# A change to a kernel

A Trainium2 kernel in Tile. Each change is traced through the code before it is run; then its result is given, and at the end why.

## The inputs

From the reference program:

~~~python
kernel_name = 'mk_adaln_d1_jaxref_r4_bd4b18'
~~~

The reference program's inputs, by name, type and shape:

~~~text
L0_attn_x: float32 [8, 1024, 256]
L0_attn_A: float32 [256, 256]
L0_attn_B: float32 [256, 256]
L0_attn_C: float32 [256, 256]
L0_attn_gamma: float32 [256]
L0_attn_beta: float32 [256]
L0_ffn_wf: float32 [256, 256]
L0_ffn_uf: float32 [256, 256]
L0_ffn_bf: float32 [256]
L0_ffn_wi: float32 [256, 256]
L0_ffn_ui: float32 [256, 256]
L0_ffn_bi: float32 [256]
L0_ffn_wc: float32 [256, 256]
L0_ffn_uc: float32 [256, 256]
L0_ffn_bc: float32 [256]
L0_ffn_wo: float32 [256, 256]
L0_ffn_uo: float32 [256, 256]
L0_ffn_bo: float32 [256]
L0_ffn_in_c: float32 [256]
L0_c: float32 [8, 256]
L0_wmod: float32 [256, 1536]
~~~

## The kernel

This version passes the check below.

~~~python
from collections import deque
from contextlib import ExitStack
import concourse.bass as bass
import concourse.tile as tile
from concourse import mybir
from concourse.masks import make_identity
from concourse._compat import with_exitstack
F32 = mybir.dt.float32
I32 = mybir.dt.int32
AF = mybir.ActivationFunctionType
ALU = mybir.AluOpType
AX = mybir.AxisListType
PSUM = bass.MemoryType.PSUM
DRAM = bass.MemoryType.DRAM
P = 128
NB = 8
S = 1024
D = 256
KC = D // P
J = 16
L = S // J
WARM = 56
UNIT = 8
GROUP = 16
NGROUP = L // GROUP
TOL = 2.0 ** -20
EPS = 1e-5
FLOOR = 0.25
@with_exitstack
def adaln_kernel(
    ctx: ExitStack,
    tc: tile.TileContext,
    x: bass.AP,
    A: bass.AP,
    B: bass.AP,
    C: bass.AP,
    gamma: bass.AP,
    beta: bass.AP,
    wf: bass.AP,
    uf: bass.AP,
    bf: bass.AP,
    wi: bass.AP,
    ui: bass.AP,
    bi: bass.AP,
    wc: bass.AP,
    uc: bass.AP,
    bc: bass.AP,
    wo: bass.AP,
    uo: bass.AP,
    bo: bass.AP,
    in_c: bass.AP,
    c: bass.AP,
    wmod: bass.AP,
    out: bass.AP,
):
    nc = tc.nc
    ctx.enter_context(tc.manual_schedule())
    const = ctx.enter_context(tc.tile_pool(name="const", bufs=1))
    big = ctx.enter_context(tc.tile_pool(name="big", bufs=1))
    ld = ctx.enter_context(tc.tile_pool(name="ld", bufs=6))
    late = ctx.enter_context(tc.tile_pool(name="late", bufs=1))
    gates_p = ctx.enter_context(tc.tile_pool(name="gates_p", bufs=5))
    cpool = ctx.enter_context(tc.tile_pool(name="cpool", bufs=2))
    small = ctx.enter_context(tc.tile_pool(name="small", bufs=3))
    dram = ctx.enter_context(tc.tile_pool(name="dram", bufs=1, space=DRAM))
    psum = ctx.enter_context(tc.tile_pool(name="psum", bufs=3, space=PSUM))
    def bank(shape, name, tag="mm", bufs=3):
        n = 1
        for v in shape[1:]:
            n *= v
        t = psum.tile([P, 512], F32, tag=tag, name=name, bufs=bufs)[: shape[0], :n]
        if len(shape) == 3:
            t = t.rearrange("p (a b) -> p a b", a=shape[1])
        return t
    def rec_bank(wide=False):
        return bank([P, KC, NB * J], "rec", *(("mm", 3) if wide else ("rec", 2)))
    def load_tile(name):
        return ld.tile([P, 2, D], F32, tag="ld", name=name)
    T = big.tile([P, KC, NB, L * J], F32, name="T")
    H = big.tile([P, KC, NB, L * J], F32, name="H")
    E = big.tile([P, KC, NB, J + 1], F32, name="E")
    def at_step(s):
        return slice(s * J, (s + 1) * J)
    ident = const.tile([P, P], F32, name="ident")
    make_identity(nc, ident)
    mhalf = const.tile([P, 4], F32, name="mhalf")
    nc.gpsimd.memset(mhalf, -0.5)
    ones = const.tile([P, 1], F32, name="ones")
    nc.gpsimd.memset(ones, 1.0)
    nc.gpsimd.memset(E, 0.0)
    wT = {n: const.tile([P, KC, D], F32, name=f"{n}T") for n in
          ("A", "B", "C", "wf", "uf", "wi", "ui", "wc", "uc", "wo", "uo")}
    bias = {n: const.tile([P, KC], F32, name=f"{n}_col") for n in ("bf", "bi", "bc", "in_c")}
    first = {n: const.tile([P, KC], F32, name=f"{n}_first") for n in ("bf", "bi", "bc")}
    bo_bc = const.tile([P, D], F32, name="bo_bc")
    mods = const.tile([P, 4, NB], F32, name="mods")
    gg = const.tile([P, NB, D], F32, name="gg")
    gbeta = const.tile([P, NB, D], F32, name="gbeta")
    gb = const.tile([P, NB, D], F32, name="gb")
    scT = const.tile([P, KC, NB], F32, name="scT")
    scR = const.tile([P, KC, P], F32, name="scR")
    rows = dram.tile([3, NB * D], F32, name="rows")
    h1_rows = dram.tile([NB, S, D], F32, name="h1_rows")
    def unit_rows(t, b, u):
        return t[b].rearrange("(j s) d -> s j d", j=J)[u * UNIT : (u + 1) * UNIT]
    def by_step(t):
        return t.rearrange("b (j s) d -> (b j) s d", j=J)
    def x_place(u):
        spots = {2: (0, 2), 3: (0, 3), 4: (1, 3)}
        if u in (0, 1):
            return [gates_p.tile([P, 2, D], F32, tag="gate", name=f"x{u}") for _ in range(4)]
        if u in spots:
            k, pair = spots[u]
            t = H[:, k, :, pair * 2 * P : (pair + 1) * 2 * P]
        else:
            t = {5: gg, 6: gbeta, 7: gb}[u]
        return [t[:, :4, :], t[:, 4:, :]]
    def load_mod(col, queue):
        w = load_tile(f"wm_{col}")
        queue.dma_start(w, wmod[:, col * D : (col + 1) * D].rearrange("(k p) j -> p k j", p=P))
        return w
    def load_weight(src, name, queue):
        w = load_tile(f"{name}_nat")
        queue.dma_start(w, src.rearrange("(o p) i -> p o i", p=P))
        return w
    def silu_c():
        pair = load_tile("c_sb")
        c_sb, sig = pair[:NB, 0, :], pair[:NB, 1, :]
        nc.scalar.dma_start(c_sb, c)
        return c_sb, sig
    def silu_t(c_sb, sig):
        nc.scalar.activation(sig, c_sb, AF.Sigmoid)
        nc.vector.tensor_tensor(sig, c_sb, sig, ALU.mult)
        ps = bank([P, KC, NB], "scT_ps")
        for k in range(KC):
            nc.tensor.transpose(ps[:, k, :], sig[:, k * P : (k + 1) * P], ident[:NB, :NB])
        nc.scalar.copy(scT, ps)
        nc.vector.tensor_copy(
            scR.rearrange("p k (b j) -> p k b j", b=NB),
            ps.unsqueeze(3).to_broadcast([P, KC, NB, J]),
        )
    def mod_rows(w, i):
        ps = bank([P, D], f"row_ps_{i}", "gate")
        for k in range(KC):
            nc.tensor.matmul(ps, scR[:, k, :], w[:, k, :], start=(k == 0), stop=(k == KC - 1))
        if i == 0:
            nc.scalar.copy(row_mod[:, 0, :], ps)
        else:
            nc.scalar.add(row_mod[:, 1, :], ps, 1.0)
    def mod_cols(w, i, j0):
        ps = bank([P, 2, NB], f"mod_ps_{i}", "gate")
        for o in range(KC):
            for k in range(KC):
                nc.tensor.matmul(
                    ps[:, o, :], w[:, k, o * P : (o + 1) * P], scT[:, k, :],
                    start=(k == 0), stop=(k == KC - 1),
                )
            yield 4
        dst = mods[:, j0 + 2 * i : j0 + 2 * i + 2, :]
        if i == 0:
            nc.scalar.copy(dst, ps)
        else:
            nc.scalar.add(dst, ps, 1.0)
    def gate_rows(wa, wb, gm):
        ps = bank([NB, 2, D], "gate_ps", "gate")
        for g, w in enumerate((wa, wb)):
            for k in range(KC):
                nc.tensor.matmul(
                    ps[:, g, :], scT[:, k, :], w[:, k, :], start=(k == 0), stop=(k == KC - 1)
                )
        sgn, mag = load_tile("sgn")[:NB, :, :], load_tile("mag")[:NB, :, :]
        nc.vector.tensor_scalar(sgn, ps, 0.0, 2.0, ALU.is_ge, ALU.mult)
        nc.vector.tensor_scalar(sgn, sgn, -1.0, None, ALU.add)
        yield
        nc.vector.tensor_tensor(mag, sgn, ps, ALU.mult)
        yield
        nc.vector.scalar_tensor_tensor(mag, mag, FLOOR, sgn, ALU.max, ALU.mult)
        yield
        for i in range(2):
            nc.vector.tensor_tensor(sgn[:, i, :], mag[:, 0, :], gm[:, i, :], ALU.mult)
        for i, src in enumerate((sgn[:, 0, :], sgn[:, 1, :], mag[:, 1, :])):
            nc.sync.dma_start(rows[i].rearrange("(b d) -> b d", b=NB), src)
    def spread(i):
        dst = (gbeta, gg, gb)[i]
        nc.sync.dma_start(dst.rearrange("p b d -> p (b d)"), rows[(1, 0, 2)[i]].partition_broadcast(P))
    def transposed(name, w, tag, copy=None):
        ps = bank([P, KC, D], f"{name}_ps", tag)
        for k in range(KC):
            for o in range(KC):
                nc.tensor.transpose(
                    ps[:, k, o * P : (o + 1) * P], w[:, o, k * P : (k + 1) * P], ident
                )
            yield 2
        (copy or nc.scalar.copy)(wT[name], ps)
    def whole(parts):
        for _ in parts:
            pass
    def first_bias():
        for n, w in (("bf", "uf"), ("bi", "ui"), ("bc", "uc")):
            ps = bank([P, KC], f"{n}_ps", "gate")
            for m in range(KC):
                for k in range(KC):
                    nc.tensor.matmul(
                        ps[:, m : m + 1], wT[w][:, k, m * P : (m + 1) * P],
                        bias["in_c"][:, k : k + 1], start=(k == 0), stop=(k == KC - 1),
                    )
            for m in range(KC):
                nc.scalar.activation(
                    first[n][:, m : m + 1], ps[:, m : m + 1], AF.Identity,
                    bias=bias[n][:, m : m + 1],
                )
            yield 8
    def stats(dst, src, tag):
        st = small.tile([P, 6], F32, tag=f"st{tag}", name=f"st{tag}")
        nc.vector.bn_stats(st, src)
        nc.vector.bn_aggr(dst, st)
    def rstd_of(mv, n, tag):
        v = small.tile([P, n], F32, tag=f"v{tag}", name=f"v{tag}")
        nc.vector.tensor_scalar(v, mv[:, :, 1], EPS, None, ALU.add)
        r = small.tile([P, n], F32, tag=f"r{tag}", name=f"r{tag}")
        nc.gpsimd.tensor_tensor(r, v, mhalf[:, :n], ALU.pow)
        return r
    class FirstNorm:
        def __init__(self, keep=False):
            self.keep, self.tiles, self.ends, self.known, self.tp = keep, [], {}, {}, {}
        def load(self, s0, t):
            n = t.shape[1]
            nc.sync.dma_start(t, by_step(x)[:, s0 : s0 + n, :])
            self.tiles += [(s0 + q, t[:, q, :]) for q in range(n)]
            if self.keep:
                self.ends[s0 + n - 1] = (s0, t)
        def load_unit(self, u):
            for i, t in enumerate(x_place(u)):
                self.load(u * UNIT + i * t.shape[1], t)
        def measure(self, i):
            if i >= len(self.tiles):
                return
            n = 2 if i < 4 else 4
            if i % n == 0:
                self.mv = small.tile([P, 4, 2], F32, tag="mv1", name="mv1")[:, :n, :]
            stats(self.mv[:, i % n, :], self.tiles[i][1], "1")
            if i % n == n - 1:
                r = rstd_of(self.mv, n, "1")
                for q in range(n):
                    self.known[i - i % n + q] = (self.mv[:, q, 0:1], r[:, q : q + 1])
        def shift(self, i):
            if i >= len(self.tiles):
                return
            row, (m, r) = self.tiles[i][1], self.known.pop(i)
            nc.vector.scalar_tensor_tensor(
                row, row, m, row_mod[:, 1, :], ALU.subtract, ALU.mult
            )
            nc.vector.scalar_tensor_tensor(row, row, r, row_mod[:, 0, :], ALU.mult, ALU.add)
            if self.tiles[i][0] in self.ends:
                s0, t = self.ends[self.tiles[i][0]]
                nc.sync.dma_start(by_step(h1_rows)[:, s0 : s0 + t.shape[1], :], t)
        def turn(self, i):
            if i >= len(self.tiles):
                return
            tp = self.tp[i] = bank([P, KC, P], "tp1", "gate")
            for k in range(KC):
                nc.tensor.transpose(
                    tp[:, k, :], self.tiles[i][1][:, k * P : (k + 1) * P], ident
                )
        def place(self, i):
            if i in self.tp:
                nc.scalar.copy(T[:, :, :, at_step(self.tiles[i][0])], split(self.tp.pop(i)))
    def seed_b(s, wide=False):
        ps = rec_bank(wide)
        for k in range(KC):
            for m in range(KC):
                nc.tensor.matmul(
                    ps[:, m, :], wT["B"][:, k, m * P : (m + 1) * P], T[:, k, :, at_step(s)],
                    start=(k == 0 and m == 0), stop=False, skip_group_check=True,
                )
        return ps
    def seed_h(s):
        ps = rec_bank()
        nc.scalar.copy(split(ps), H[:, :, :, at_step(s)])
        return ps
    def split(ps):
        return ps.rearrange("p k (b j) -> p k b j", b=NB)
    def keep_b(ps, s):
        nc.scalar.copy(H[:, :, :, at_step(s)], split(ps))
    def add_a(ps, src):
        for k in range(KC):
            for m in range(KC):
                nc.tensor.matmul(
                    ps[:, m, :], wT["A"][:, k, m * P : (m + 1) * P], src[:, k, :, :],
                    start=False, stop=(k == KC - 1), skip_group_check=True,
                )
    starts, ends = E[:, :, :, 0:J], E[:, :, :, 1 : J + 1]
    class Sweep:
        def __init__(self, keep, direct=0):
            self.keep, self.direct, self.src, self.ps = keep, direct, starts, {}
        def seed(self, s):
            if s < L and s not in self.ps:
                self.ps[s] = seed_b(s) if s < self.direct else seed_h(s)
        def step(self, s):
            ps = self.ps.pop(s)
            add_a(ps, self.src)
            self.seed(s + 1)
            if self.keep:
                dst = H[:, :, :, at_step(s)]
            elif s == L - 1:
                dst = ends
            else:
                dst = split(load_tile("h")[:, :, : NB * J])
            nc.scalar.activation(dst, split(ps), AF.Tanh)
            self.src = dst
    class Behind:
        def __init__(self):
            self.xt, self.py, self.r3, self.po, self.pre, self.o = {}, {}, {}, {}, {}, {}
            self.ct, self.ut, self.h1 = {}, {}, {}
        def at(self, i):
            g, b = divmod(i, NB)
            return g, b, slice(g * 2 * P, (g + 1) * 2 * P)
        def load(self, i):
            g, b, _ = self.at(i)
            for name, to, src in (("xt", self.xt, x), ("h1", self.h1, h1_rows)):
                t = to[i] = load_tile(name)
                for q in range(2):
                    nc.sync.dma_start(t[:, q, :], unit_rows(src, b, 2 * g + q))
        def add_beta(self, i):
            g, b, _ = self.at(i)
            nc.gpsimd.tensor_tensor(
                self.xt[i], self.xt[i],
                gbeta[:, b, :].unsqueeze(1).to_broadcast([P, 2, D]), ALU.add,
            )
        def project(self, i, quads=(0, 1)):
            g, b, _ = self.at(i)
            if 0 in quads:
                self.py[i] = bank([P, 2, D], "py")
            py = self.py[i]
            for q in quads:
                cq = slice((2 * g + q) * P, (2 * g + q + 1) * P)
                for k in range(KC):
                    nc.tensor.matmul(
                        py[:, q, :], H[:, k, b, cq], wT["C"][:, k, :],
                        start=(k == 0), stop=(k == KC - 1),
                    )
        def norms(self, i, between=None):
            g, b, cols = self.at(i)
            py, xt, h1 = self.py.pop(i), self.xt.pop(i), self.h1.pop(i)
            nc.vector.tensor_tensor(py, py, h1, ALU.add)
            mv = small.tile([P, 2, 2], F32, tag="mv2", name="mv2")
            for q in range(2):
                stats(mv[:, q, :], py[:, q, :], "2")
            r = rstd_of(mv, 2, "2")
            for q in range(2):
                nc.vector.scalar_tensor_tensor(
                    T[:, q, b, cols], py[:, q, :], mv[:, q, 0:1], gg[:, b, :],
                    ALU.subtract, ALU.mult,
                )
            mv3 = small.tile([P, 2, 2], F32, tag="mv3", name="mv3")
            for q in range(2):
                nc.vector.scalar_tensor_tensor(
                    H[:, q, b, cols], T[:, q, b, cols], r[:, q : q + 1], xt[:, q, :],
                    ALU.mult, ALU.add,
                )
                stats(mv3[:, q, :], H[:, q, b, cols], "3")
            r3 = rstd_of(mv3, 2, "3")
            if between is not None:
                between()
            nmr = small.tile([P, 2], F32, tag="nmr", name="nmr")
            for q in range(2):
                nc.vector.tensor_scalar(
                    nmr[:, q : q + 1], mv3[:, q, 0:1], r3[:, q : q + 1], -1.0, ALU.mult, ALU.mult
                )
            self.r3[i] = (nmr, r3)
        def second_rows(self, i):
            g, b, cols = self.at(i)
            nmr, r3 = self.r3.pop(i)
            for q in range(2):
                nc.scalar.activation(
                    T[:, q, b, cols], H[:, q, b, cols], AF.Identity,
                    bias=nmr[:, q : q + 1], scale=r3[:, q : q + 1],
                )
        def second(self, i):
            g, b, cols = self.at(i)
            tp = bank([P, KC, 2 * P], "tp2")
            for q in range(2):
                for k in range(KC):
                    nc.tensor.transpose(
                        tp[:, k, q * P : (q + 1) * P],
                        T[:, q, b, g * 2 * P + k * P : g * 2 * P + (k + 1) * P], ident,
                    )
            for k in range(KC):
                nc.scalar.activation(
                    T[:, k, b, cols], tp[:, k, :], AF.Identity,
                    bias=mods[:, k, b : b + 1], scale=mods[:, 2 + k, b : b + 1],
                )
        names = (("i", "wi", "ui", "bi", AF.Sigmoid), ("g", "wc", "uc", "bc", AF.Tanh),
                 ("f", "wf", "uf", "bf", AF.Sigmoid))
        def gates_x(self, i):
            g, b, cols = self.at(i)
            for n, w, u, bs, func in self.names:
                pre = self.pre[i, n] = bank([P, KC, 2 * P], f"p{n}", "gate")
                for m in range(KC):
                    for k in range(KC):
                        nc.tensor.matmul(
                            pre[:, m, :], wT[w][:, k, m * P : (m + 1) * P], T[:, k, b, cols],
                            start=(m == 0 and k == 0), stop=(b == 0 and k == KC - 1),
                            skip_group_check=True,
                        )
        def gates_c(self, i):
            g, b, cols = self.at(i)
            if b == 0:
                self.ct[g] = cpool.tile([P, KC, 2 * P], F32, tag="c", name="ct")
            ct, act = self.ct[g], {}
            for n, w, u, bs, func in self.names:
                pre = self.pre.pop((i, n))
                if b > 0:
                    for m in range(KC):
                        for k in range(KC):
                            nc.tensor.matmul(
                                pre[:, m, :], wT[u][:, k, m * P : (m + 1) * P], ct[:, k, :],
                                start=False, stop=True, skip_group_check=True,
                            )
                act[n] = gates_p.tile([P, KC, 2 * P], F32, tag="gate", name=f"g{n}")
                col = (first if b == 0 else bias)[bs]
                for m in range(KC):
                    nc.scalar.activation(
                        act[n][:, m, :], pre[:, m, :], func, bias=col[:, m : m + 1]
                    )
            nc.gpsimd.tensor_tensor(act["i"], act["i"], act["g"], ALU.mult)
            if b == 0:
                for m in range(KC):
                    nc.vector.scalar_tensor_tensor(
                        ct[:, m, :], act["f"][:, m, :], bias["in_c"][:, m : m + 1],
                        act["i"][:, m, :], ALU.mult, ALU.add,
                    )
            else:
                nc.vector.tensor_tensor(act["f"], act["f"], ct, ALU.mult)
                nc.vector.tensor_tensor(ct, act["f"], act["i"], ALU.add)
        def last_c(self, g):
            ct = self.ct.pop(g)
            pu = bank([P, 2, D], "pu")
            for q in range(2):
                for k in range(KC):
                    nc.tensor.matmul(
                        pu[:, q, :], ct[:, k, q * P : (q + 1) * P], wT["uo"][:, k, :],
                        start=(k == 0), stop=(k == KC - 1),
                    )
            ut = self.ut[g] = late.tile([P, 2, D], F32, tag="ut", name="ut")
            nc.vector.tensor_tensor(ut, pu, bo_bc.unsqueeze(1).to_broadcast([P, 2, D]), ALU.add)
        def out_mm(self, i, tag="mm", split=False):
            g, b, cols = self.at(i)
            po = None
            for q in range(2):
                cq = slice((2 * g + q) * P, (2 * g + q + 1) * P)
                if po is None or split:
                    po = bank([P, 2, D], "po", tag if q == 0 else "mm")
                self.po[i, q] = po
                for k in range(KC):
                    nc.tensor.matmul(
                        po[:, q, :], T[:, k, b, cq], wT["wo"][:, k, :],
                        start=(k == 0), stop=(k == KC - 1),
                    )
        def out_add(self, i):
            g, b, cols = self.at(i)
            po = [self.po.pop((i, q)) for q in range(2)]
            o = self.o[i] = load_tile("o")
            for q in range(2) if po[0] is not po[1] else [slice(0, 2)]:
                src = po[0] if po[0] is po[1] else po[q]
                nc.vector.tensor_tensor(o[:, q], src[:, q], self.ut[g][:, q], ALU.add)
                nc.scalar.activation(o[:, q], o[:, q], AF.Tanh)
        def out_tail(self, i):
            g, b, cols = self.at(i)
            o = self.o.pop(i)
            last = i == NGROUP * NB - 1
            for q in range(2) if last else [slice(0, 2)]:
                row = gb[:, b, :]
                if not last:
                    row = row.unsqueeze(1).to_broadcast([P, 2, D])
                nc.vector.tensor_tensor(o[:, q], o[:, q], row, ALU.mult)
                add = nc.vector if last else nc.gpsimd
                add.tensor_tensor(H[:, q, b, cols], H[:, q, b, cols], o[:, q], ALU.add)
                for h in (q,) if last else range(2):
                    queue = nc.scalar if last and h else nc.sync
                    queue.dma_start(unit_rows(out, b, 2 * g + h), H[:, h, b, cols])
        def run(self, sweep=None, make=None, compare=None):
            n = NGROUP * NB
            lag = 3
            steps = deque(range(GROUP, L)) if sweep is not None else ()
            checks = []
            def step():
                if steps:
                    s = steps.popleft()
                    sweep.step(s)
                    if s == L - 1:
                        checks.append(compare())
            def have(i):
                return 0 <= i < n
            if sweep is None:
                self.load(0)
                self.add_beta(0)
            for t in range(n + lag + NB + 2):
                j, o = t - lag, t - lag - NB
                for check in checks:
                    next(check, None)
                if have(t + 1):
                    self.load(t + 1)
                if have(j):
                    self.gates_c(j)
                early = sweep is not None and t < lag
                if not early:
                    if have(t):
                        self.project(t)
                    step()
                else:
                    step()
                    self.project(t, (0,))
                    step()
                    self.project(t, (1,))
                    self.norms(t)
                    step()
                    if have(t - 1):
                        self.second_rows(t - 1)
                        make(4)
                        self.second(t - 1)
                    make(8 if t < lag - 1 else 99)
                    step()
                if have(j + 1):
                    self.gates_x(j + 1)
                wait = j >= 0 and j % NB == 0
                if have(t - 1) and not early:
                    self.second_rows(t - 1)
                    if not wait:
                        self.second(t - 1)
                last = t == n + lag - 1
                if have(o):
                    if t < n + lag:
                        self.out_mm(o)
                    if wait and have(t - 1):
                        self.second(t - 1)
                    self.out_add(o)
                elif wait and have(t - 1):
                    self.second(t - 1)
                if last:
                    self.out_mm(o + 1, "gate")
                if have(j) and j % NB == NB - 1:
                    self.last_c(j // NB)
                if have(o + 1) and t >= n + lag - 1:
                    if not last:
                        self.out_mm(o + 1, "gate" if t % 2 else "mm", split=o + 2 == n)
                if have(o - 1):
                    self.out_tail(o - 1)
                if have(t) and not early:
                    self.norms(t)
                if have(t + 1):
                    self.add_beta(t + 1)
                if not early:
                    step()
    c_sb, sig = silu_c()
    norm = FirstNorm(True)
    wm = [load_mod(0, nc.scalar), load_mod(1, nc.scalar)]
    x1 = x_place(1)
    norm.load(UNIT, x1[0])
    nat = {n: load_weight(w, n, nc.sync) for n, w in (("B", B), ("A", A))}
    for q in range(1, 4):
        norm.load(UNIT + 2 * q, x1[q])
    for u in range(2, UNIT):
        norm.load_unit(u)
    silu_t(c_sb, sig)
    row_mod = late.tile([P, 2, D], F32, tag="ut", name="row_mod")
    norm.measure(0)
    norm.measure(1)
    for i in range(2):
        mod_rows(wm[i], i)
    whole(transposed("B", nat["B"], "mm", nc.vector.tensor_copy))
    for i in range(2):
        norm.shift(i)
        norm.turn(i)
        norm.place(i)
    norm.measure(2)
    norm.measure(3)
    whole(transposed("A", nat["A"], "mm"))
    def gate_tables():
        wa, wb = load_mod(2, nc.sync), load_mod(5, nc.sync)
        gm = load_tile("gm")[:NB, :, :]
        nc.sync.dma_start(gm[:, 0, :], gamma.partition_broadcast(NB))
        nc.sync.dma_start(gm[:, 1, :], beta.partition_broadcast(NB))
        nc.sync.dma_start(bo_bc, bo.partition_broadcast(P))
        for n, v in (("bf", bf), ("bi", bi), ("bc", bc), ("in_c", in_c)):
            nc.sync.dma_start(bias[n], v.rearrange("(k p) -> p k", p=P))
        yield
        yield
        for _ in gate_rows(wa, wb, gm):
            yield
    def weights():
        todo = [("C", C), ("wi", wi), ("wc", wc), ("wf", wf), (3, None), (4, None),
                ("ui", ui), ("uc", uc), ("uf", uf), (None, None), ("wo", wo), ("uo", uo)]
        ahead, done = deque(), 0
        def fetch():
            while todo and len(ahead) < 4:
                n, w = todo.pop(0)
                if n is None:
                    ahead.append((n, None))
                elif w is None:
                    ahead.append((n, load_mod(n, nc.sync)))
                else:
                    ahead.append((n, load_weight(w, n, nc.sync)))
        fetch()
        yield 0
        while ahead:
            n, w = ahead.popleft()
            done += 1
            if n is None:
                parts = first_bias()
            elif n in (3, 4):
                parts = mod_cols(w, n - 3, 0)
            else:
                parts = transposed(
                    n, w, "gate", nc.vector.tensor_copy if done < 9 else nc.scalar.copy
                )
            yield from parts
            fetch()
    def make(records):
        while records > 0:
            n = next(made, None)
            if n is None:
                return
            records -= n
    tables, made = gate_tables(), weights()
    def ahead(i):
        norm.shift(i + 4)
        norm.measure(i + 8)
    ps = {}
    for i in range(2):
        s = L - WARM + i
        ps[s] = seed_b(s, True)
        keep_b(ps[s], s)
        norm.shift(i + 2)
        norm.turn(i + 2)
        norm.measure(i + 4)
    norm.measure(6)
    norm.measure(7)
    sweep = Sweep(True, direct=L - WARM)
    src = None
    for s in range(L - WARM, L):
        m = s - (L - WARM)
        cur = ps.pop(s)
        if src is not None:
            add_a(cur, src)
        if m == 2 * UNIT:
            norm.load_unit(0)
        src = ends if s == L - 1 else H[:, :, :, at_step(s % (L - WARM))]
        nc.scalar.activation(src, split(cur), AF.Tanh)
        norm.place(m + 2)
        norm.place(m + 3)
        ahead(m)
        if s + 2 < L:
            ps[s + 2] = seed_b(s + 2, True)
            keep_b(ps[s + 2], s + 2)
        else:
            sweep.seed(s + 2 - L)
        norm.turn(m + 4)
        if s >= 33 and s % 3 == 0:
            next(tables, None)
    for _ in tables:
        pass
    behind = Behind()
    for s in range(GROUP):
        sweep.step(s)
        norm.place(WARM + 2 + s)
        norm.place(WARM + 3 + s)
        ahead(WARM + s)
        norm.turn(WARM + 4 + s)
        if s == UNIT:
            for i in range(3):
                spread(i)
        if s == 0:
            next(made)
        if s >= GROUP // 2:
            make(6)
        if s == 10:
            behind.load(0)
            behind.add_beta(0)
    flag = const.tile([1, 1], I32, name="flag")
    def compare():
        diff, near = load_tile("diff"), load_tile("near")
        diff, near = (
            t.rearrange("p k d -> p (k d)")[:, : KC * NB * J].rearrange("p (a j) -> p a j", j=J)
            for t in (diff, near)
        )
        nc.vector.tensor_tensor(
            diff, H[:, :, :, at_step(L - 1)].rearrange("p k b j -> p (k b) j"),
            E[:, :, :, 1:].rearrange("p k b j -> p (k b) j"), ALU.subtract,
        )
        nc.vector.tensor_scalar(near, diff, TOL, None, ALU.is_le)
        nc.vector.scalar_tensor_tensor(near, diff, -TOL, near, ALU.is_ge, ALU.mult)
        count = small.tile([P, 1], F32, tag="count", name="count")
        nc.vector.tensor_reduce(count, near, AX.XY, ALU.add)
        yield
        total = bank([1, 1], "total")
        nc.tensor.matmul(total, count, ones, start=True, stop=True)
        nc.vector.tensor_scalar(flag, total, float(P * KC * NB * J), None, ALU.not_equal)
    behind.run(sweep, make, compare)
    again = nc.values_load(flag[0:1, 0:1], min_val=0, max_val=1)
    with tc.If(again != 0):
        row_mod = late.tile([P, 2, D], F32, tag="ut", name="row_mod")
        for i in range(2):
            mod_rows(load_mod(i, nc.sync), i)
        for u in range(L // UNIT):
            redo = FirstNorm()
            for q in range(0, UNIT, 2):
                redo.load(u * UNIT + q, load_tile("xs"))
            for i in range(UNIT):
                redo.measure(i)
            for i in range(UNIT):
                redo.shift(i)
                redo.turn(i)
                redo.place(i)
            for s in range(u * UNIT, (u + 1) * UNIT):
                keep_b(seed_b(s), s)
        for keep in (False, True):
            with tc.For_i(0, 1 if keep else J - 1, 1):
                again_sweep = Sweep(keep)
                again_sweep.seed(0)
                for s in range(L):
                    again_sweep.step(s)
        Behind().run()
_INS = ['L0_attn_x', 'L0_attn_A', 'L0_attn_B', 'L0_attn_C', 'L0_attn_gamma', 'L0_attn_beta',
        'L0_ffn_wf', 'L0_ffn_uf', 'L0_ffn_bf', 'L0_ffn_wi', 'L0_ffn_ui', 'L0_ffn_bi',
        'L0_ffn_wc', 'L0_ffn_uc', 'L0_ffn_bc', 'L0_ffn_wo', 'L0_ffn_uo', 'L0_ffn_bo',
        'L0_ffn_in_c', 'L0_c', 'L0_wmod']
_OUTS = [((NB, S, D), 'float32')]
def kernel(**inputs):
    import numpy as _np
    import concourse.bacc as _bacc
    import concourse.tile as _tile
    from concourse import mybir as _mybir
    from concourse.bass_utils import run_bass_kernel_spmd as _run
    nc = _bacc.Bacc("TRN2", target_bir_lowering=False, num_devices=1)
    arrays, args = {}, []
    for name in _INS:
        a = _np.ascontiguousarray(inputs[name])
        arrays[f"in_{name}_dram"] = a
        args.append(nc.dram_tensor(f"in_{name}_dram", a.shape, _mybir.dt.from_np(a.dtype), kind="ExternalInput").ap())
    for i, (shape, dtype) in enumerate(_OUTS):
        dt = _mybir.dt.from_np(_np.dtype(dtype))
        args.append(nc.dram_tensor(f"out_{i}_dram", shape, dt, kind="ExternalOutput").ap())
    with _tile.TileContext(nc) as tc:
        adaln_kernel(tc, *args)
    r = _run(nc, [arrays], core_ids=[0])
    got = tuple(r.results[0][f"out_{i}_dram"] for i in range(len(_OUTS)))
    return got[0]
~~~

## The check

Each version is built for the chip and then run in the instruction-level simulator with its race detector on. The run must end, and the outputs must be finite and agree with the reference within bounds. A version can fail by a data race, a semaphore race, a deadlock, NaN or inf, wrong values, a read of memory that it has not written, or a refusal by the build. The simulator fills memory that was never written with NaN and refuses most reads of bytes that still belong to an earlier tile. Tile gives a tile its slot at its first write; tiles of one tag take their slots in the order in which the code first writes them, while other ready work may be reordered; a deadlock over slots is found when the kernel is built.

## Change 1, to the kernel above

~~~diff
--- before.py
+++ after.py
@@ -217,7 +217,7 @@
     def rstd_of(mv, n, tag):
         v = small.tile([P, n], F32, tag=f"v{tag}", name=f"v{tag}")
         nc.vector.tensor_scalar(v, mv[:, :, 1], EPS, None, ALU.add)
-        r = small.tile([P, n], F32, tag=f"r{tag}", name=f"r{tag}")
+        r = small.tile([P, n], F32, tag=f"r{tag}", name=f"r{tag}", bufs=6)
         nc.gpsimd.tensor_tensor(r, v, mhalf[:, :n], ALU.pow)
         return r
     class FirstNorm:
@@ -315,10 +315,13 @@
         def at(self, i):
             g, b = divmod(i, NB)
             return g, b, slice(g * 2 * P, (g + 1) * 2 * P)
-        def load(self, i):
+        def load(self, i, pool=None):
             g, b, _ = self.at(i)
             for name, to, src in (("xt", self.xt, x), ("h1", self.h1, h1_rows)):
-                t = to[i] = load_tile(name)
+                if pool is None:
+                    t = to[i] = load_tile(name)
+                else:
+                    t = to[i] = pool.tile([P, 2, D], F32, tag="gate", name=name)
                 for q in range(2):
                     nc.sync.dma_start(t[:, q, :], unit_rows(src, b, 2 * g + q))
         def add_beta(self, i):
@@ -327,54 +330,51 @@
                 self.xt[i], self.xt[i],
                 gbeta[:, b, :].unsqueeze(1).to_broadcast([P, 2, D]), ALU.add,
             )
-        def project(self, i, quads=(0, 1)):
+        def project(self, i, halves=(0, 1)):
             g, b, _ = self.at(i)
-            if 0 in quads:
-                self.py[i] = bank([P, 2, D], "py")
-            py = self.py[i]
-            for q in quads:
+            py = bank([P, len(halves), D], "py")
+            self.py[i, halves] = py
+            for n, q in enumerate(halves):
                 cq = slice((2 * g + q) * P, (2 * g + q + 1) * P)
                 for k in range(KC):
                     nc.tensor.matmul(
-                        py[:, q, :], H[:, k, b, cq], wT["C"][:, k, :],
+                        py[:, n, :], H[:, k, b, cq], wT["C"][:, k, :],
                         start=(k == 0), stop=(k == KC - 1),
                     )
-        def norms(self, i, between=None):
+        def norms(self, i, halves=(0, 1)):
             g, b, cols = self.at(i)
-            py, xt, h1 = self.py.pop(i), self.xt.pop(i), self.h1.pop(i)
-            nc.vector.tensor_tensor(py, py, h1, ALU.add)
-            mv = small.tile([P, 2, 2], F32, tag="mv2", name="mv2")
-            for q in range(2):
-                stats(mv[:, q, :], py[:, q, :], "2")
-            r = rstd_of(mv, 2, "2")
-            for q in range(2):
+            py, xt, h1 = self.py.pop((i, halves)), self.xt[i], self.h1[i]
+            n = len(halves)
+            nc.vector.tensor_tensor(py, py, h1[:, halves[0] : halves[0] + n, :], ALU.add)
+            mv = small.tile([P, 2, 2], F32, tag="mv2", name="mv2")[:, :n, :]
+            for m in range(n):
+                stats(mv[:, m, :], py[:, m, :], "2")
+            r = rstd_of(mv, n, "2")
+            for m, q in enumerate(halves):
                 nc.vector.scalar_tensor_tensor(
-                    T[:, q, b, cols], py[:, q, :], mv[:, q, 0:1], gg[:, b, :],
+                    T[:, q, b, cols], py[:, m, :], mv[:, m, 0:1], gg[:, b, :],
                     ALU.subtract, ALU.mult,
                 )
-            mv3 = small.tile([P, 2, 2], F32, tag="mv3", name="mv3")
-            for q in range(2):
+            mv3 = small.tile([P, 2, 2], F32, tag="mv3", name="mv3")[:, :n, :]
+            for m, q in enumerate(halves):
+                row = xt[:, q, :] if halves == (0,) else H[:, q, b, cols]
                 nc.vector.scalar_tensor_tensor(
-                    H[:, q, b, cols], T[:, q, b, cols], r[:, q : q + 1], xt[:, q, :],
-                    ALU.mult, ALU.add,
-                )
-                stats(mv3[:, q, :], H[:, q, b, cols], "3")
-            r3 = rstd_of(mv3, 2, "3")
-            if between is not None:
-                between()
-            nmr = small.tile([P, 2], F32, tag="nmr", name="nmr")
-            for q in range(2):
+                    row, T[:, q, b, cols], r[:, m : m + 1], xt[:, q, :], ALU.mult, ALU.add
+                )
+                stats(mv3[:, m, :], row, "3")
+            r3 = rstd_of(mv3, n, "3")
+            nmr = small.tile([P, 2], F32, tag="nmr", name="nmr", bufs=6)[:, :n]
+            for m, q in enumerate(halves):
                 nc.vector.tensor_scalar(
-                    nmr[:, q : q + 1], mv3[:, q, 0:1], r3[:, q : q + 1], -1.0, ALU.mult, ALU.mult
-                )
-            self.r3[i] = (nmr, r3)
+                    nmr[:, m : m + 1], mv3[:, m, 0:1], r3[:, m : m + 1], -1.0, ALU.mult, ALU.mult
+                )
+                self.r3[i, q] = (nmr[:, m : m + 1], r3[:, m : m + 1])
         def second_rows(self, i):
             g, b, cols = self.at(i)
-            nmr, r3 = self.r3.pop(i)
             for q in range(2):
+                nmr, r3 = self.r3.pop((i, q))
                 nc.scalar.activation(
-                    T[:, q, b, cols], H[:, q, b, cols], AF.Identity,
-                    bias=nmr[:, q : q + 1], scale=r3[:, q : q + 1],
+                    T[:, q, b, cols], H[:, q, b, cols], AF.Identity, bias=nmr, scale=r3
                 )
         def second(self, i):
             g, b, cols = self.at(i)
@@ -510,17 +510,20 @@
                     step()
                 else:
                     step()
-                    self.project(t, (0,))
+                    self.project(t, (1,))
+                    nc.gpsimd.tensor_copy(H[:, 0, self.at(t)[1], self.at(t)[2]], self.xt[t][:, 0, :])
+                    self.norms(t, (1,))
                     step()
-                    self.project(t, (1,))
-                    self.norms(t)
+                    make(6)
                     step()
                     if have(t - 1):
                         self.second_rows(t - 1)
-                        make(4)
+                        make(2)
                         self.second(t - 1)
-                    make(8 if t < lag - 1 else 99)
+                    else:
+                        make(6)
                     step()
+                    make(6 if t < lag - 1 else 99)
                 if have(j + 1):
                     self.gates_x(j + 1)
                 wait = j >= 0 and j % NB == 0
@@ -612,7 +615,7 @@
                 parts = mod_cols(w, n - 3, 0)
             else:
                 parts = transposed(
-                    n, w, "gate", nc.vector.tensor_copy if done < 9 else nc.scalar.copy
+                    n, w, "gate", nc.scalar.copy if done < 4 else nc.vector.tensor_copy
                 )
             yield from parts
             fetch()
@@ -672,11 +675,22 @@
                 spread(i)
         if s == 0:
             next(made)
-        if s >= GROUP // 2:
-            make(6)
-        if s == 10:
-            behind.load(0)
+        if s == 5:
+            behind.load(0, gates_p)
+            behind.load(1, gates_p)
             behind.add_beta(0)
+            behind.add_beta(1)
+        if s == UNIT - 1:
+            make(4)
+        if s >= UNIT:
+            if s in (8, 10, 12):
+                behind.project(s // 2 - 4, (0,))
+                behind.norms(s // 2 - 4, (0,))
+            else:
+                make(6)
+        if s == 9:
+            behind.load(2)
+            behind.add_beta(2)
     flag = const.tile([1, 1], I32, name="flag")
     def compare():
         diff, near = load_tile("diff"), load_tile("near")
~~~

### Trace

1. Hunks, in order.
- `rstd_of`: tags `r1`, `r2`, `r3` go from 3 to 6 slots.
- `load(i, pool=None)`: can place `xt`, `h1` in `gates_p`, tag "gate" (5 slots).
- `project`/`norms`: work by `halves`; keys become `(i, halves)`; `xt`, `h1` are indexed, no longer popped; half `(0,)` writes its row into `xt` instead of `H`; `nmr` gets 6 slots; `r3` is keyed `(i, q)`.
- `second_rows`: pops per q.
- Early branch of `run`: projects half 1 only, copies `xt[t][:, 0, :]` into `H`, with new `make` counts.
- `weights`: copy engine swapped by `done`.
- Sweep loop: loads 0 and 1 at s=5 with `add_beta`; half-0 work at s=8, 10, 12; load 2 at s=9; `make` schedule moved.

2. Space. Does the growth fit? Three r tags and `nmr` each gain 3 slots; at 32 B each that is 12 × 32 = 384 B. In bytes, taking small tiles as padded to 32 B: const 50176 (weights 22528, three tables 24576, rest 3072); big 131072 + 1088; ld 12288; gates_p 10240; cpool 4096; late 2048; small before 14 tags × 3 × 32 = 1344. The sum is 212352, and 212736 after. The Trainium skill gives about 208 KiB usable, 212992. It fits on that padding.

3. Slots of `nmr` and `r3`. Allocation order is (0,0), (1,0), (2,0), (0,1), (1,1), then `second_rows(0)` at t=1, then (2,1) as the sixth. The seventh, at t=3, takes the slot of (0,0), whose readers come earlier in the code. Six slots suffice.

4. "gate" slots at s=5. Four tiles follow the four of unit 0 (list indices 56..63). `ahead(WARM + s)` shifts index 60+s, so index 63 at s=3; `norm.turn(WARM + 4 + s)` also reaches 63 at s=3. All readers of the x0 tiles precede s=5 in the code, and `h1_rows` for steps 0..7 is stored at those shifts. The new tiles' last readers are at t=0 for item 0 and at s=10 or t=1 for item 1; `gates_c` starts at t=3. No cycle here.

5. Does half 0 clobber live data? At s=8 `project(0, (0,))` reads `H[:, k, 0, 0:128]`, steps 0..7, all stored. `norms` writes `T[:, 0, 0, 0:256]`. The last `seed_b` in the sweep is step 7, issued in `sweep.step(6)`; the last `place` of index 63 is at s=5. `T` is free. `H` is untouched because `row = xt[:, q, :] if halves == (0,)`. At t=0 `step()` runs step 16 first, reading step 15 of `H`; then `project(t, (1,))` reads columns 128..255; only afterwards does the gpsimd copy overwrite `H[:, 0, b, 0:256]`. That order is kept by tracked dependencies on the same tile.

6. Who writes `gbeta` before `add_beta` reads it? At s=5 the new code runs `behind.add_beta(0)` and `behind.add_beta(1)`, each reading `gbeta[:, b, :]`. The table is written by `spread(0)`, `dst = (gbeta, gg, gb)[i]`, under `if s == UNIT:`, and UNIT is 8. That guard is unchanged. At s=5 `gbeta` still holds unit 6 of x: `t = {5: gg, 6: gbeta, 7: gb}[u]`, steps 48..55, shifted in place into h1 rows. So `xt[0]` and `xt[1]` get x plus h1 rows of step 48 or 49. Before the change the call stood at s=10, after the spread. Tracked ordering makes the spread wait for these reads, so it is no race; the bytes belong to the same tile and are written, so it is no unwritten read. The values are finite and wrong. `add_beta(2)` at s=9 comes after the spread and is right; `gg` at s=8 is also right, because the spread lines precede the projection in that trip.

7. Where does the wrong `xt[0]` go? At s=8 `norms(0, (0,))` adds it to the normalised row in `xt[0][:, 0, :]`; at t=0 that is copied to `H`, and half 1 adds `xt[0][:, 1, :]` in the same way. `H` feeds `second_rows`, the gates, the carried `ct` and the final sum in `out_tail`. Rows of batch 0, group 0 (steps 0..15) leave with an error of the size of h1 minus gate times beta, which is far from rounding.

8. Does `run` load the prepared items again? Its lines `if have(t + 1): self.load(t + 1)` and `self.add_beta(t + 1)` are not in the diff. At t=0 `load(1)` rebinds `self.xt[1]` to a fresh ld tile; `add_beta(1)` at the end of t=0 adds the true table. At t=1 the copy takes `xt[1][:, 0, :]`, which is x plus beta only: the half-0 projection written into the older tile at s=10 is lost. The same happens for item 2, reloaded at t=1. Meanwhile `r3` and `nmr` for half 0 still come from the older row. A second, independent source of finite wrong values, for steps 0..7 of batches 1 and 2. It also replaces the bad `xt[1]` of step 6, so for item 1 the stale `gbeta` survives only through the half-0 statistics.

9. Do these reloads deadlock the 6 ld slots? Records by trip: s=7 gives 4, s=9 gives 10, s=11 gives 16, s=13 gives 24, s=14 gives 32, s=15 gives 38, inside "uc". Weight tiles live at t=0: uc, uf, wo, three. The first load of item 2 ended its use at s=12, so `load(1)` makes five. During t=0 the two `make(6)` after norms, then the last one, reach 44, 52 and 60, inside `first_bias`; wo and uo are live. At t=1 `load(2)` gives 2 + 2 + 2 = 6. It fits exactly. At t=2 `load(3)` follows the release of item 1. No cycle.

10. Remaining places. The `make` calls up to t=2 finish the weights before `gates_x(0)`. "C" is transposed by `make(4)` at s=7, before the first projection; its copy is issued only when the generator resumes after the last yield. `make(4)` consumes yields 2 and 2 and stops, so is `wT["C"]` written before s=8? In `transposed`, `(copy or nc.scalar.copy)(wT[name], ps)` stands after the loop, so it runs only at the next `next(made)`, at s=9. At s=8 `project(0, (0,))` therefore reads `wT["C"]` before any write in code order.

11. Consequence of step 10, tested again. s=0 takes the `yield 0`. At s=7 `records` goes 4, 2, 0 and the `while records > 0` ends with the generator suspended after k=1. At s=8 the branch calls no `make`. Nothing else resumes `made`, since `tables` is a separate generator and is exhausted. So the moving operand `wT["C"][:, k, :]` is a const tile with no earlier writer, and a tile gets its slot at its first write. This precedes both value faults, and holds on every schedule: a read of never-written memory.

12. Weighing. Steps 6 and 8 would give finite wrong output, unless the flagged redo recomputed everything. Step 11 comes first: the read of `wT["C"]` at s=8 has no earlier write, so the tile has no data and perhaps no slot. The forecast is a failure by a read of unwritten memory, ahead of wrong values.

Verdict before the run: it reads memory that it has not written, or goes out of bounds (chance of passing: 2 in 100).

### Result

The version read memory that it had not written, or went out of bounds.

~~~text
RuntimeError: Attempt to read data for sbuf tensor CT_98 (id: 14) accessed memory that's uninitialized
~~~

## Trying a fix

Steps 10 and 11 found it: likely `CT_98` is the tile named `CT`, `wT["C"]`, uncopied after `make(4)`. `make(6)` resumes the generator. Steps 6 and 8 name two value faults, mended too: `gbeta` before its spread, and reloads that discard half 0.

~~~diff
--- before.py
+++ after.py
@@ -500,5 +500,5 @@
                 for check in checks:
                     next(check, None)
-                if have(t + 1):
+                if have(t + 1) and (sweep is None or t + 1 >= lag):
                     self.load(t + 1)
                 if have(j):
@@ -552,5 +552,5 @@
                 if have(t) and not early:
                     self.norms(t)
-                if have(t + 1):
+                if have(t + 1) and (sweep is None or t + 1 >= lag):
                     self.add_beta(t + 1)
                 if not early:
@@ -674,4 +674,6 @@
             for i in range(3):
                 spread(i)
+            behind.add_beta(0)
+            behind.add_beta(1)
         if s == 0:
             next(made)
@@ -679,8 +681,6 @@
             behind.load(0, gates_p)
             behind.load(1, gates_p)
-            behind.add_beta(0)
-            behind.add_beta(1)
         if s == UNIT - 1:
-            make(4)
+            make(6)
         if s >= UNIT:
             if s in (8, 10, 12):
~~~

The third resume at s=7 issues the `wT["C"]` copy. Beta is added after the spread, and items 1 and 2 keep their half-0 rows. Records reach 6, 12, 20, 28, 34 and 40 by s=15, then 68 after t=0; the weights end in t=1. The ld peak is 4 weights plus item 2, six tiles; at t=2 only items 2 and 3 remain. A missed order between halves is the leftover risk, and it looks small. Chance of passing: 88 in 100.

The patched version passed the check.

The run confirms that the three mends together pass; no run tested one of them alone, and the patched version was not run on a chip. The patch cures the read: `make(6)` emits the copy at s=7. It gives up the early adds for items 0 and 1, now at s=8, and keeps the half-0 work. Moving the copy ahead of the last `yield 2` in `transposed` is another place.

## Why change 1 failed

The rule is that a tile must be written in code order before it is read: Tile follows that order, so no edge makes a read wait for a later write. It comes from the code and the check's text. The older kernel has the same late copy, but its `make(6)` calls from s=8 resume the generator long before its first `project`. On a chip (not run) the matmul would multiply by whatever SBUF held.

The trace in hindsight. The forecast was right, and steps 10 and 11 decided it. One remark in step 11, repeated in step 12, is false: the read of `wT["C"]` does not precede both value faults, since `add_beta(0)` and `add_beta(1)` add the stale `gbeta` at s=5, before the read at s=8. The forecast does not rest on that remark, because neither add reads unwritten memory. The doubt in step 12 whether the tile has "perhaps no slot" is settled: a named SBUF tensor was read at run time, and the build went through. The value faults of steps 6 and 8 follow from the code, but the failing run stopped before its outputs could be compared, and no run kept them with the read mended. The patched version has neither: the adds follow `spread` at s=8, and `t + 1 >= lag` skips the reloads of items 1 and 2.

To carry over. When a consumer is moved close behind work issued by a budgeted generator, count its resumptions and check whether the final write stands before or after the last yield that the budget reaches.
